# A change to a kernel

A Trainium2 kernel in raw Bass. Each change is traced through the code before it is run; then its result is given, and at the end why.

## The inputs

From the reference program:

~~~python
kernel_name = 'mk_decoder_postln_d1_seqx_r4_d3e54d'
~~~

The reference program's inputs, by name, type and shape:

~~~text
x: float32 [8, 256, 512]
ctx_2048: float32 [8, 256, 512]
L0_attn_Wi: float32 [512, 512]
L0_attn_Wf: float32 [512, 512]
L0_attn_Wg: float32 [512, 512]
L0_attn_w_norm: float32 [512]
L0_attn_Wo: float32 [512, 512]
L0_xattn_w: float32 [512]
L0_xattn_u: float32 [512]
L0_ffn_w_gate_up: float32 [2816, 512]
L0_ffn_w_down: float32 [512, 1408]
~~~

## The kernel

This version passes the check below. Parts that the changes do not touch are left out, as marked.

~~~python
import concourse.bass as bass
from concourse import mybir
from contextlib import ExitStack
F32 = mybir.dt.float32
F32R = mybir.dt.float32r
F16 = mybir.dt.float16
BF16 = mybir.dt.bfloat16
ALU = mybir.AluOpType
ACT = mybir.ActivationFunctionType
AX = mybir.AxisListType
P = 128
BATCHES, T, D, I = 8, 256, 512, 1408
DB = D // P
TB = T // P
# ... lines 15 to 22 left out
NC = len(CHUNKS)
PARTS = [(0, (IB + 1) // 2), ((IB + 1) // 2, IB // 2)]
UP_LOADS = 2 * IB // 2
LOADS = UP_LOADS + DB
RING = 3
# ... lines 28 to 33 stand in the diff
    with ctx:
        def sb(name, shape, dt=F32):
            return ctx.enter_context(nc.sbuf_tensor(name, shape, dt))
        def sem(name):
            return ctx.enter_context(nc.semaphore(name))
        def wait(eng, s, value):
            if not isinstance(value, int) or value > 0:
                eng.wait_ge(s, value)
        def wait_apart(eng, s, value):
            eng.wait_ge(consts_ready, 1)
            eng.wait_ge(s, value)
# ... lines 45 to 50 stand in the diff
        zero_bias = sb("zero_bias", [P, 1])
        gate_bias = sb("gate_bias", [P, 1])
# ... lines 53 to 55 left out
        wo_low = sb("wo_low", [P, DB, D], F32R)
        w_norm_col = sb("w_norm_col", [P, DB])
# ... lines 58 to 65 stand in the diff
        row_scale = sb("row_scale", [P, ROWS])
        row_inv = sb("row_inv", [P, ROWS])
        scale_rows = sb("scale_rows", [P, ROWS * P])
        forget = sb("forget", [P, DB, T])
        x_high = sb("x_high", [P, DB, T], F32R)
        x_low = sb("x_low", [P, DB, T], F32R)
        x_sb = sb("x_sb", [P, TB, D])
        inp = sb("inp", [P, DB, T])
        gate = sb("gate", [P, DB, T])
        xg_high = sb("xg_high", [P, DB, T], F32R)
        xg_low = sb("xg_low", [P, DB, T], F32R)
# ... lines 77 to 81 left out
        mv1 = sb("mv1", [P, TB, 2])
        ve1 = sb("ve1", [P, TB])
# ... lines 84 to 97 stand in the diff
        ve2 = sb("ve2", [P, TB])
        rstd2 = sb("rstd2", [P, TB])
# ... lines 100 to 103 left out
        xqT = sb("xqT", [P, 2, DB, T], BF16)
# ... lines 105 to 119 left out
        turn_ps = ctx.enter_context(nc.psum_tensor("turn_ps", [P, 1024], F32))
        slot_ps = ctx.enter_context(nc.psum_tensor("slot_ps", [P, 2, 1024], F32))
        turn_feat = turn_ps[:, :].rearrange("p (c t) -> p c t", c=DB)
# ... lines 123 to 126 left out
            return slot_ps[:, s, 0:n // 2].bitcast(F16)
# ... lines 128 to 136 stand in the diff
            return blocks(t, h).rearrange("p c t -> p (c t)")
# ... lines 138 to 150 left out
        OUT_PROJ = 3
# ... lines 152 to 158 stand in the diff
        halves = list(staging)
        identity_zeroed = sem("identity_zeroed")
        identity_ready = sem("identity_ready")
        consts_ready = sem("consts_ready")
# ... lines 163 to 165 left out
        f_low = sem("f_low")
# ... lines 167 to 172 stand in the diff
        row_scale_ready = sem("row_scale_ready")
# ... lines 174 to 203 left out
        rstd1_ready = sem("rstd1_ready")
# ... lines 205 to 220 stand in the diff
        y0_ready = sem("y0_ready")
        y_ready = sem("y_ready")
# ... lines 223 to 233 left out
        xq_turned = sem("xq_turned")
# ... lines 235 to 260 left out
        def _(sp):
            def load_xT(b):
                wait(sp, h_ready, b)
                sp.dma_start(forget[:, :, :], xT[b]).then_inc(xT_loaded, 16)
            def load_x(b):
                wait(sp, z1_ready, b * TB)
                sp.dma_start(x_sb[:, :, :], x[b]).then_inc(x_loaded, 16)
            def load_half(k):
                m, half = k
                if m == OUT_PROJ:
                    sp.wait_ge(f_low, half + 1)
                    sp.wait_ge(half_high, half + 1)
# ... lines 273 to 280 stand in the diff
                if q < UP_LOADS:
                    sp.dma_start(ring[:, q % RING, 0:2 * D].rearrange("p (a d) -> p a d", a=2),
                                 w_gate_up[:, 2 * q:2 * q + 2, :]).then_inc(row_loaded[q % RING], 16)
                else:
                    sp.dma_start(ring[:, q % RING, :],
                                 w_down[:, q - UP_LOADS, :]).then_inc(row_loaded[q % RING], 16)
            def load_columns():
                sp.dma_start(w_norm_col[:, :], w_norm).then_inc(cols_loaded, 16)
                sp.dma_start(w_col[:, :], w).then_inc(cols_loaded, 16)
                sp.dma_start(u_col[:, :], u).then_inc(cols_loaded, 16)
            def store_scales(k):
                first, end, loads = SPREADS[k]
                sp.wait_ge(row_scale_ready, loads)
                sp.dma_start(scratch[0, first * P:end * P].rearrange("(r p) -> p r", p=P),
                             row_scale[:, first:end],
                             allow_slow_non_contiguous=True).then_inc(scales_stored[k], 16)
            def spread_scales(k):
                first, end, _ = SPREADS[k]
                sp.wait_ge(scales_stored[k], 16)
# ... lines 300 to 302 left out
            def store(n, b, par):
                sp.wait_ge(y3_ready, n + 1)
                sp.dma_start(out[b, par], y3[:, par, :]).then_inc(out_stored[par], 16)
# ... lines 306 to 359 left out
        def _(pe):
# ... lines 361 to 367 left out
            def project(b, k):
# ... lines 369 to 372 left out
                if isinstance(b, int) and b == 0:
# ... lines 374 to 376 left out
                    else:
                        pe.wait_ge(ig_low, 2 * m)
                if k < 2:
                    wait(pe, z1_ready, b * TB - TB + k + 1)
# ... lines 381 to 388 left out
            def sum_squares(b):
                pe.wait_ge(sq_sum_ready, b + 1)
                if isinstance(b, int) and b == 0:
                    pe.wait_ge(consts_ready, 1)
                wait(pe, z2_ready, 2 * b)
# ... lines 394 to 408 left out
            def turn_keys(b, h):
                pe.wait_ge(x1_ready, b * TB + TB)
                pe.wait_ge(msq_ready, b + 1)
                wait(pe, xq_ready, b)
                for t in range(TB):
                    for c in range(2 * h, 2 * h + 2):
                        last = nc.tensor.transpose(turn_feat[:, c, t * P:(t + 1) * P],
# ... lines 416 to 424 stand in the diff
                        last = nc.tensor.transpose(turn_tok[:, t, c * P:(c + 1) * P],
                                                   num[:, c, t * P:(t + 1) * P], identity[:, :])
                last.then_inc(y_turned, 1)
            def turn_inputs(b):
# ... lines 429 to 435 left out
                last.then_inc(xq_turned, 1)
            def mlp_up(b, par, t, chunks=range(NC)):
                n = b * TB + t
                for c in chunks:
# ... lines 440 to 443 left out
                    if c == 0:
# ... lines 445 to 448 left out
                        wait(pe, hq_ready, 2 * n - 2)
                    elif c == 1:
                        wait(pe, down_read, n - 1)
# ... lines 452 to 634 left out
        def _(act):
            def read_projection(b, k):
# ... lines 637 to 639 left out
                if m == 1:
                    wait(act, x1_ready, b * TB)
                if m == 2:
                    wait(act, sumsq_done, b)
# ... lines 644 to 648 left out
                else:
                    nc.scalar.activation(dst[:, e, :], src, ACT.Silu,
                                         bias=zero_bias[:, :]).then_inc(proj_read, 1)
            def forget_gate(b):
                act.wait_ge(proj_read, b * PROJ + 2)
                nc.scalar.activation(forget[:, :, :], forget[:, :, :], ACT.Identity,
                                     bias=gate_bias[:, :], scale=0.5).then_inc(forget_ready, 1)
            def split_x(b):
                act.wait_ge(xT_loaded, b * 16 + 16)
                wait(act, proj_done, b * PROJ)
                nc.scalar.activation(x_high[:, :, :], forget[:, :, :], ACT.Identity,
                                     bias=zero_bias[:, :]).then_inc(x_high_ready, 1)
            def split_states(b):
                act.wait_ge(xg_ready, b + 1)
                wait(act, wo_done, b * TB)
                nc.scalar.activation(xg_high[:, :, :], inp[:, :, :], ACT.Identity,
                                     bias=zero_bias[:, :]).then_inc(xg_high_ready, 1)
            def split_half(k):
                m, half = k
                act.wait_ge(half_loaded[k], 16)
                if m == OUT_PROJ:
                    act.wait_ge(cols_loaded, 48)
                    for j in range(2):
                        e = 2 * half + j
                        last = nc.scalar.activation(wo_high[:, e, :], staging[k][:, j, :],
                                                    ACT.Identity, bias=zero_bias[:, :],
                                                    scale=w_norm_col[:, e:e + 1])
                else:
                    last = nc.scalar.activation(proj_high[:, m, 2 * half:2 * half + 2, :],
                                                staging[k], ACT.Identity, bias=zero_bias[:, :])
                last.then_inc(half_high, 1)
            def square(b):
# ... lines 681 to 714 stand in the diff
                nc.scalar.activation(z2[:, t, :], x2[:, par, t, :], ACT.Identity,
                                     bias=round_bias[:, :],
                                     scale=x2_inv[:, t:t + 1]).then_inc(x2_rounded, 1)
            def read_inputs(b, par):
                act.wait_ge(xq_turned, b + 1)
                wait(act, mlp_done, (b - 1) * TB * NC)
                nc.scalar.activation(xqT[:, par, :, :], turn_16, ACT.Identity,
                                     bias=half_bias[:, :]).then_inc(xq_ready, 1)
# ... lines 723 to 736 left out
            def read_hidden(n, t, part):
                act.wait_ge(hq_turned, 2 * n + part + 1)
                wait(act, down_done, n)
                first, count = PARTS[part]
                nc.scalar.activation(
                    hqT[:, first:first + count, :].rearrange("p i t -> p (i t)"),
                    part_16((t + 1 + NC) % 2, part), ACT.Identity,
                    bias=half_bias[:, :]).then_inc(hq_ready, 1)
            def keep_rows(q):
# ... lines 746 to 753 left out
                nc.scalar.activation(dst, src, ACT.Identity,
# ... lines 755 to 761 stand in the diff
            def silu_tables():
                nc.scalar.preload_act_table_set("silu_and_others")
            def iteration(b, par):
                n = b * TB
# ... lines 766 to 775 stand in the diff
                round_hidden(n - 1, 1, 0)
# ... lines 777 to 804 left out
            act.wait_ge(consts_ready, 1)
# ... lines 806 to 833 left out
                keep_rows(q)
# ... lines 835 to 845 stand in the diff
            read_projection(1, 2)
# ... lines 847 to 867 left out
            keep_rows(14)
# ... lines 869 to 879 stand in the diff
            silu(0, 0, 0, [0])
# ... lines 881 to 903 left out
            with act.Fori(2, BATCHES - 2, 2) as b:
# ... lines 905 to 914 stand in the diff
            round_hidden(11, 1, 0)
# ... lines 916 to 954 left out
        def _(pool):
            def split_x(b):
                pool.wait_ge(x_high_ready, b + 1)
                nc.gpsimd.tensor_tensor(x_low[:, :, :], forget[:, :, :],
                                        x_high[:, :, :].bitcast(F32),
                                        ALU.subtract).then_inc(x_low_ready, 1)
# ... lines 961 to 968 left out
            def sum_blocks(b):
                pool.wait_ge(sq_ready, b + 1)
                nc.gpsimd.tensor_tensor(sq[:, 0:2, :], sq[:, 0:2, :], sq[:, 2:4, :],
                                        ALU.add).then_inc(sq_pair_ready, 1)
                pool.wait_ge(sq_pair_ready, b + 1)
                nc.gpsimd.tensor_tensor(sq[:, 0, :], sq[:, 0, :], sq[:, 1, :],
                                        ALU.add).then_inc(sq_sum_ready, 1)
            def rms_scale(b):
                pool.wait_ge(msq_ready, b + 1)
                wait(pool, z1_ready, b * TB)
                nc.gpsimd.tensor_tensor(rms[:, :], msq[:, :], minus_half[:, :],
                                        ALU.pow).then_inc(rms_ready, 1)
            def rstd_1(b):
                pool.wait_ge(ve1_ready, b + 1)
# ... lines 983 to 1012 stand in the diff
                nc.gpsimd.tensor_tensor(rstd2[:, :], ve2[:, :], minus_half[:, :],
                                        ALU.pow).then_inc(rstd2_ready, 1)
            def hidden(b, t, chunks=range(NC)):
                n = b * TB + t
                for c in chunks:
# ... lines 1018 to 1021 left out
                    nc.gpsimd.tensor_tensor(hid, hid, gate_buf[:, at:at + width],
                                            ALU.mult).then_inc(hid_ready, 1)
            def residual_3(n, par, t):
                pool.wait_ge(down_read, n + 1)
                nc.gpsimd.tensor_tensor(z3[:, t, :], z3[:, t, :], x2[:, par, t, :],
                                        ALU.add).then_inc(z3_ready, 1)
            def rstd_3(n, t):
                pool.wait_ge(ve3_ready, n + 1)
                wait(pool, y3_ready, n - 1)
                nc.gpsimd.tensor_tensor(rstd3[:, t:t + 1], ve3[:, t:t + 1], minus_half[:, 0:1],
                                        ALU.pow).then_inc(rstd3_ready, 1)
# ... lines 1033 to 1052 stand in the diff
                hidden(b, 1, [1])
                rstd_3(n - 1, 1)
                rms_scale(b + 2)
# ... lines 1056 to 1067 stand in the diff
            nc.gpsimd.affine_select(out=identity[:, :], in_=identity[:, :],
                                    compare_op=ALU.not_equal, fill=1.0, base=0,
# ... lines 1070 to 1073 left out
            pool.wait_ge(consts_ready, 1)
# ... lines 1075 to 1081 left out
            for q in range(6, 9):
# ... lines 1083 to 1098 stand in the diff
            rms_scale(1)
            round_rows(13)
# ... lines 1101 to 1115 stand in the diff
            rstd_2(1)
            rms_scale(2)
# ... lines 1118 to 1122 left out
            with pool.Fori(2, BATCHES - 2, 2) as b:
# ... lines 1124 to 1141 stand in the diff
            hidden(6, 1, [1])
# ... lines 1143 to 1159 left out
        def _(dve):
            def split_half(k):
# ... lines 1162 to 1171 left out
                else:
                    nc.vector.tensor_tensor(proj_low[:, m, d, :], staging[k],
                                            proj_high[:, m, d, :].bitcast(F32),
                                            ALU.subtract).then_inc(
                                                f_low if m == 0 else ig_low, 1)
            def weigh_inputs(b):
                dve.wait_ge(forget_ready, b + 1)
                dve.wait_ge(proj_read, b * PROJ + 4)
                nc.vector.scalar_tensor_tensor(flat(inp), flat(forget), 1.0, flat(inp),
                                               ALU.subtract, ALU.mult).then_inc(inp_ready, 1)
            def recurrence(b):
                dve.wait_ge(inp_ready, b + 1)
                nc.vector.memset(forget[:, :, 0:1], 0.0).then_inc(forget_cut, 1)
                dve.wait_ge(forget_cut, b + 1)
                nc.vector.tensor_tensor_scan(flat(inp), flat(forget), flat(inp), 0.0, ALU.mult,
                                             ALU.subtract).then_inc(h_ready, 1)
            def gating(b):
                dve.wait_ge(h_ready, b + 1)
                dve.wait_ge(proj_read, b * PROJ + 6)
                nc.vector.tensor_tensor(flat(inp), flat(inp), flat(gate),
                                        ALU.mult).then_inc(xg_ready, 1)
            def split_states(b):
                dve.wait_ge(xg_high_ready, b + 1)
                nc.vector.tensor_tensor(flat(xg_low), flat(inp), flat(xg_high).bitcast(F32),
                                        ALU.subtract).then_inc(xg_low_ready, 1)
            def mean_square(b):
                dve.wait_ge(sumsq_done, b + 1)
                wait(dve, rms_ready, b)
                nc.vector.tensor_scalar(msq[:, :], sumsq_ps, 1.0 / D, EPS, ALU.mult,
                                        ALU.add).then_inc(msq_ready, 1)
            def residual_1(b, t):
# ... lines 1203 to 1206 left out
                nc.vector.scalar_tensor_tensor(z1[:, t, :], proj_ps[:, t, :], rms[:, t:t + 1],
                                               x_sb[:, t, :], ALU.mult,
                                               ALU.add).then_inc(z1_ready, 1)
            def layer_norm_1(b):
# ... lines 1211 to 1219 left out
                wait(dve, rstd1_ready, b)
                nc.vector.tensor_scalar(ve1[:, :], mv1[:, :, 1], EPS, None,
                                        ALU.add).then_inc(ve1_ready, 1)
            def normalise_1(b):
                dve.wait_ge(rstd1_ready, b + 1)
                wait(dve, k_turned, 2 * b)
                if isinstance(b, int) and b == 0:
                    dve.wait_ge(ig_low, 4)
                for t in range(TB):
# ... lines 1229 to 1272 stand in the diff
                nc.vector.tensor_tensor(z2[:, t, :], x1[:, t, :], turn_tok[:, t, :],
                                        ALU.subtract).then_inc(z2_ready, 1)
            def layer_norm_2(b):
# ... lines 1276 to 1284 left out
                wait(dve, rstd2_ready, b)
                nc.vector.tensor_scalar(ve2[:, :], mv2[:, :, 1], EPS, None,
                                        ALU.add).then_inc(ve2_ready, 1)
            def normalise_2(b, par):
                dve.wait_ge(rstd2_ready, b + 1)
                wait(dve, z3_ready, (b - 1) * TB)
                for t in range(TB):
                    nc.vector.tensor_scalar(x2[:, par, t, :], z2[:, t, :], mv2[:, t, 0:1],
                                            rstd2[:, t:t + 1], ALU.subtract,
                                            ALU.mult).then_inc(x2_ready, 1)
            def scale_2(b, par):
# ... lines 1296 to 1299 left out
                wait(dve, silu_ready, (b - 1) * TB * NC)
                wait(dve, hid_inv_ready, (b - 1) * TB)
                nc.vector.tensor_scalar(x2_scale[:, par, :], x2_max[:, :], 1.0 / QMAX, QEPS,
                                        ALU.mult, ALU.max).then_inc(x2_scale_ready, 1)
                dve.wait_ge(x2_scale_ready, b + 1)
                nc.vector.reciprocal(x2_inv[:, :], x2_scale[:, par, :]).then_inc(x2_inv_ready, 1)
            def scale_products(b, t, chunks=range(NC)):
                n = b * TB + t
                for c in chunks:
                    at, width = CHUNKS[c]
                    dve.wait_ge(mlp_done, n * NC + c + 1)
                    if c == 0:
                        if isinstance(n, int) and n == 0:
                            dve.wait_ge(scales_spread[0], 16)
                            dve.wait_ge(scales_spread[1], 16)
                        wait(dve, hid_ready, n * NC)
                        wait(dve, hq_turned, 2 * n - 2)
                    s = (t + c) % 2
                    nc.vector.tensor_tensor(gate_buf[:, at:at + width], slot_ps[:, s, 0:width],
                                            scale_rows[:, at:at + width],
                                            ALU.mult).then_inc(gate_scaled, 1)
                    nc.vector.tensor_tensor(hid_buf(t)[:, at:at + width],
                                            slot_ps[:, s, 512:512 + width],
                                            scale_rows[:, I + at:I + at + width],
                                            ALU.mult).then_inc(mlp_read, 1)
            def hidden_max(b, t, c):
                n = b * TB + t
                at, width = CHUNKS[c]
                dve.wait_ge(hid_ready, n * NC + c + 1)
                nc.vector.tensor_reduce(hid_max[:, c:c + 1], hid_buf(t)[:, at:at + width], AX.X,
                                        ALU.max,
                                        apply_absolute_value=True).then_inc(hid_max_ready, 1)
            def hidden_scale(b, par, t):
                n = b * TB + t
                dve.wait_ge(hid_max_ready, n * NC + NC)
                nc.vector.tensor_reduce(hid_top[:, :], hid_max[:, :], AX.X,
                                        ALU.max).then_inc(hid_top_ready, 1)
                dve.wait_ge(hid_top_ready, n + 1)
                nc.vector.tensor_scalar(hid_raw[:, :], hid_top[:, :], x2_scale[:, par, t:t + 1],
                                        None, ALU.mult).then_inc(hid_raw_ready, 1)
                dve.wait_ge(hid_raw_ready, n + 1)
                wait(dve, down_read, n - 1)
                nc.vector.tensor_scalar(hid_scale[:, t:t + 1], hid_raw[:, :], 1.0 / QMAX, QEPS,
                                        ALU.mult, ALU.max).then_inc(hid_scale_ready, 1)
                dve.wait_ge(hid_scale_ready, n + 1)
                nc.vector.reciprocal(hid_rec[:, :], hid_scale[:, t:t + 1]).then_inc(hid_rec_ready, 1)
                dve.wait_ge(hid_rec_ready, n + 1)
                wait(dve, hid_rounded, 2 * n - 2)
                nc.vector.tensor_scalar(hid_inv[:, t:t + 1], hid_rec[:, :],
                                        x2_scale[:, par, t:t + 1], None,
                                        ALU.mult).then_inc(hid_inv_ready, 1)
            def read_down(n, b, t):
                if isinstance(n, int) and n == 0:
                    dve.wait_ge(scales_spread[2], 16)
                dve.wait_ge(down_done, n + 1)
                wait(dve, out_stored[t], b * 16)
                s = (t + NC) % 2
                nc.vector.scalar_tensor_tensor(z3[:, t, :], slot_ps[:, s, 0:D],
                                               hid_scale[:, t:t + 1], scale_rows[:, 2 * I:],
                                               ALU.mult, ALU.mult).then_inc(down_read, 1)
            def layer_norm_3(n, t):
# ... lines 1361 to 1365 left out
                wait(dve, rstd3_ready, n - 1)
                nc.vector.tensor_scalar(ve3[:, t:t + 1], mv3[:, t, 1:2], EPS, None,
                                        ALU.add).then_inc(ve3_ready, 1)
            def normalise_3(n, t):
                dve.wait_ge(rstd3_ready, n + 1)
                nc.vector.tensor_scalar(y3[:, t, :], z3[:, t, :], mv3[:, t, 0:1],
                                        rstd3[:, t:t + 1], ALU.subtract,
                                        ALU.mult).then_inc(y3_ready, 1)
            def weigh_rows(q):
                dve.wait_ge(row_loaded[q % RING], 16 * (q // RING + 1))
                rows, cols = load_rows_of(q)
                nc.vector.tensor_reduce(row_max[:, cols], rows, AX.X, ALU.max,
                                        apply_absolute_value=True).then_inc(row_max_ready, 1)
                dve.wait_ge(row_max_ready, q + 1)
                nc.vector.tensor_scalar(row_scale[:, cols], row_max[:, cols], 1.0 / QMAX, QEPS,
                                        ALU.mult, ALU.max).then_inc(row_scale_ready, 1)
                dve.wait_ge(row_scale_ready, q + 1)
                nc.vector.reciprocal(row_inv[:, cols],
# ... lines 1384 to 1392 stand in the diff
                scale_products(b, 0, [0])
                scale_products(b, 0, [1])
                scale_products(b, 0, [2])
# ... lines 1396 to 1419 stand in the diff
                refine(b + 1, 1)
                gating(b + 2)
                scale_products(b, 1, [1])
# ... lines 1423 to 1426 left out
                scale_products(b, 1, [2])
# ... lines 1428 to 1430 left out
                normalise_3(n - 1, 1)
# ... lines 1432 to 1449 left out
            recurrence(0)
            split_half((OUT_PROJ, 0))
            gating(0)
# ... lines 1453 to 1455 left out
            for q in range(6, 8):
                weigh_rows(q)
            mean_square(0)
            weigh_rows(8)
            residual_1(0, 0)
            residual_1(0, 1)
            layer_norm_1(0)
# ... lines 1463 to 1482 stand in the diff
            residual_2(0, 1)
            weigh_rows(13)
# ... lines 1485 to 1487 left out
            weigh_rows(14)
            normalise_2(0, 0)
            residual_1(1, 1)
            scale_2(0, 0)
# ... lines 1492 to 1507 stand in the diff
            refine(1, 1)
            gating(2)
            residual_2(1, 0)
            residual_2(1, 1)
            hidden_max(0, 0, 0)
            hidden_max(0, 0, 1)
            split_states(2)
            hidden_max(0, 0, 2)
            layer_norm_2(1)
            hidden_scale(0, 0, 0)
            normalise_2(1, 1)
            scale_products(0, 1, [0])
            scale_2(1, 1)
            scale_products(0, 1, [1])
# ... lines 1522 to 1526 left out
            read_down(0, 0, 0)
# ... lines 1528 to 1532 left out
            hidden_max(5, 1, 0)
            hidden_max(5, 1, 1)
            hidden_max(5, 1, 2)
            scale_products(6, 0, [0])
            layer_norm_3(10, 0)
# ... lines 1538 to 1556 stand in the diff
            scale_products(6, 1, [0])
# ... lines 1558 to 1560 left out
            scale_products(6, 1, [1])
            normalise_2(7, 1)
            scale_products(6, 1, [2])
            scale_2(7, 1)
            layer_norm_3(11, 1)
            hidden_max(6, 1, 0)
            hidden_max(6, 1, 1)
            read_down(12, 6, 0)
            hidden_max(6, 1, 2)
# ... lines 1570 to 1635 left out
~~~

## The check

Each version is built for the chip and then run in the instruction-level simulator with its race detector on. The run must end, and the outputs must be finite and agree with the reference within bounds. A version can fail by a data race, a semaphore race, a deadlock, NaN or inf, wrong values, a read of memory that it has not written, or a refusal by the build. The simulator fills memory that was never written with NaN and refuses most reads of bytes that still belong to an earlier tile.

## Change 1, to the kernel above

~~~diff
--- before.py
+++ after.py
@@ -28,6 +28,7 @@
 ROWS = 2 * IB + DB
 SPREADS = [(0, 12, 6), (12, 2 * IB, UP_LOADS), (2 * IB, ROWS, LOADS)]
 PROJ = 6
+U_CAP, U_FREE = 72.0, 16.0
 def decoder_layer(nc, xT, x, cT, wfT, wiT, wgT, w_norm, woT, w, u, w_gate_up, w_down, out,
                   scratch):
     ctx = ExitStack()
@@ -45,6 +46,7 @@
         identity = sb("identity", [P, P])
         identity16 = sb("identity16", [P, P], F16)
         ones = sb("ones", [P, DB])
+        minus_ones = sb("minus_ones", [P, DB])
         minus_half = sb("minus_half", [P, 2])
         round_bias = sb("round_bias", [P, 1])
         half_bias = sb("half_bias", [P, 1])
@@ -58,8 +60,9 @@
         w_col = sb("w_col", [P, DB])
         u_col = sb("u_col", [P, DB])
         decay_col = sb("decay_col", [P, DB])
-        past_bias = sb("past_bias", [P, DB])
-        now_bias = sb("now_bias", [P, DB])
+        u_cap = sb("u_cap", [P, DB])
+        key_bias = sb("key_bias", [P, DB])
+        bonus_col = sb("bonus_col", [P, DB])
         w1q = sb("w1q", [P, DB, 2 * I], BF16)
         w2q = sb("w2q", [P, IB, D], BF16)
         row_max = sb("row_max", [P, ROWS])
@@ -84,14 +87,10 @@
         rstd1 = sb("rstd1", [P, TB])
         x1 = sb("x1", [P, TB, D])
         c_sb = sb("c_sb", [P, DB, T])
-        q_state = sb("q_state", [P, DB * T + 1])
-        p_state = sb("p_state", [P, DB * T + 1])
-        e_now = sb("e_now", [P, DB, T])
+        q_state = sb("q_state", [P, DB, T + 1])
+        p_state = sb("p_state", [P, DB, T + 1])
+        den = sb("den", [P, DB, T])
         num = sb("num", [P, DB, T])
-        e_past = q_state[:, 1:].rearrange("p (c t) -> p c t", c=DB)
-        ev_past = p_state[:, 1:].rearrange("p (c t) -> p c t", c=DB)
-        den = q_state[:, 0:DB * T].rearrange("p (c t) -> p c t", c=DB)
-        rec = e_now
         z2 = num[:, :, :].rearrange("p (t a) c -> p t (a c)", t=TB)
         stats2 = sb("stats2", [P, TB, 6])
         mv2 = sb("mv2", [P, TB, 2])
@@ -128,9 +127,6 @@
         def part_16(s, part):
             n = PARTS[part][1] * P
             return slot_ps[:, s, part * 512:part * 512 + n // 2].bitcast(F16)
-        def half_of(state, h, shift):
-            n = DB // 2 * T
-            return state[:, h * n + shift:(h + 1) * n + shift]
         def blocks(t, h):
             return t[:, h * (DB // 2):(h + 1) * (DB // 2), :]
         def flat_half(t, h):
@@ -152,7 +148,7 @@
         staging = {
             (0, 0): x2[:, 0], (0, 1): x2[:, 1],
             (1, 0): num[:, :, :].rearrange("p (t a) c -> p t (a c)", t=2),
-            (1, 1): e_now[:, :, :].rearrange("p (t a) c -> p t (a c)", t=2),
+            (1, 1): den[:, :, :].rearrange("p (t a) c -> p t (a c)", t=2),
             (2, 0): x1[:, :, :], (2, 1): z3[:, :, :],
             (OUT_PROJ, 0): x2[:, 0], (OUT_PROJ, 1): x2[:, 1],
         }
@@ -167,6 +163,7 @@
         ig_low = sem("ig_low")
         wo_low_ready = sem("wo_low_ready")
         biases_ready = sem("biases_ready")
+        u_capped = sem("u_capped")
         decay_col_ready = sem("decay_col_ready")
         row_loaded = [sem(f"row_loaded{r}") for r in range(RING)]
         row_max_ready = sem("row_max_ready")
@@ -205,16 +202,13 @@
         x1_ready = sem("x1_ready")
         c_loaded = sem("c_loaded")
         k_turned = sem("k_turned")
-        e_past_ready = sem("e_past_ready")
-        e_now_ready = sem("e_now_ready")
-        ev_past_ready = sem("ev_past_ready")
-        ev_now_ready = sem("ev_now_ready")
+        e_ready = sem("e_ready")
+        ev_ready = sem("ev_ready")
         q_ready = sem("q_ready")
         p_ready = sem("p_ready")
-        den_summed = sem("den_summed")
         den_ready = sem("den_ready")
-        num_summed = sem("num_summed")
         num_ready = sem("num_ready")
+        first_ready = sem("first_ready")
         ln_ready = sem("ln_ready")
         rec_ready = sem("rec_ready")
         newton_ready = sem("newton_ready")
@@ -273,8 +267,8 @@
                 sp.dma_start(staging[k], (wfT, wiT, wgT, woT)[m][:, 2 * half:2 * half + 2, :]
                              ).then_inc(half_loaded[k], 16)
             def load_c(b):
-                wait(sp, ev_past_ready, 2 * b)
-                wait(sp, num_ready, 2 * b)
+                wait(sp, ev_ready, 2 * b)
+                wait(sp, first_ready, b)
                 sp.dma_start(c_sb[:, :, :], cT[b]).then_inc(c_loaded, 16)
             def load_rows(q):
                 wait(sp, rows_turned, q - RING + 1)
@@ -416,9 +410,8 @@
                                                    x1[:, t, c * P:(c + 1) * P], identity[:, :])
                 last.then_inc(k_turned, 1)
             def turn_values(b, h):
-                pe.wait_ge(y_ready, 2 * b + h + 1)
-                pe.wait_ge(e_past_ready, 2 * b + 2)
-                pe.wait_ge(e_now_ready, 2 * b + 2)
+                pe.wait_ge(y_ready, 2 * b + 2)
+                pe.wait_ge(first_ready, b + 1)
                 pe.wait_ge(msq_ready, b + 1)
                 for t in range(TB):
                     for c in range(2 * h, 2 * h + 2):
@@ -681,34 +674,21 @@
                 act.wait_ge(xg_ready, b + 1)
                 nc.scalar.activation(sq[:, :, :], inp[:, :, :], ACT.Square,
                                      bias=zero_bias[:, :]).then_inc(sq_ready, 1)
-            def exp_past(b, h):
+            def exponential(b, h):
                 act.wait_ge(k_turned, 2 * b + h + 1)
-                wait(act, y_ready, 2 * b)
                 if isinstance(b, int) and b == 0:
-                    act.wait_ge(ig_low, 4)
                     act.wait_ge(biases_ready, 2)
                 for c in range(2 * h, 2 * h + 2):
-                    last = nc.scalar.activation(e_past[:, c, :], turn_feat[:, c, :], ACT.Exp,
-                                                bias=past_bias[:, c:c + 1])
-                last.then_inc(e_past_ready, 1)
-            def exp_now(b, h):
-                act.wait_ge(k_turned, 2 * b + h + 1)
-                wait(act, y_ready, 2 * b)
-                if isinstance(b, int) and b == 0:
-                    act.wait_ge(ig_low, 4)
-                    act.wait_ge(biases_ready, 2)
-                for c in range(2 * h, 2 * h + 2):
-                    last = nc.scalar.activation(e_now[:, c, :], turn_feat[:, c, :], ACT.Exp,
-                                                bias=now_bias[:, c:c + 1])
-                last.then_inc(e_now_ready, 1)
+                    last = nc.scalar.activation(turn_feat[:, c, :], turn_feat[:, c, :], ACT.Exp,
+                                                bias=key_bias[:, c:c + 1])
+                last.then_inc(e_ready, 1)
             def logarithm(b, h):
                 act.wait_ge(den_ready, 2 * b + h + 1)
-                act.wait_ge(ev_now_ready, 2 * b + h + 1)
-                nc.scalar.activation(blocks(rec, h), blocks(den, h), ACT.Ln,
+                nc.scalar.activation(blocks(turn_feat, h), blocks(den, h), ACT.Ln,
                                      bias=zero_bias[:, :]).then_inc(ln_ready, 1)
             def reciprocal(b, h):
                 act.wait_ge(ln_ready, 2 * b + h + 1)
-                nc.scalar.activation(blocks(rec, h), blocks(rec, h), ACT.Exp,
+                nc.scalar.activation(blocks(turn_feat, h), blocks(turn_feat, h), ACT.Exp,
                                      bias=zero_bias[:, :], scale=-1.0).then_inc(rec_ready, 1)
             def round_2(b, par, t):
                 act.wait_ge(x2_inv_ready, b + 1)
@@ -755,7 +735,10 @@
                                      bias=half_bias[:, :]).then_inc(rows_kept, 1)
             def decay():
                 act.wait_ge(cols_loaded, 48)
+                act.wait_ge(biases_ready, 2)
                 nc.scalar.activation(decay_col[:, :], w_col[:, :], ACT.Exp,
+                                     bias=zero_bias[:, :])
+                nc.scalar.activation(bonus_col[:, :], u_cap[:, :], ACT.Exp,
                                      bias=zero_bias[:, :]).then_inc(decay_col_ready, 1)
             def exp_tables():
                 nc.scalar.preload_act_table_set("natural_log_exp_and_others")
@@ -766,10 +749,8 @@
                 split_x(b + 2)
                 silu(b, par, 0, [0])
                 exp_tables()
-                exp_past(b + 1, 0)
-                exp_past(b + 1, 1)
-                exp_now(b + 1, 0)
-                exp_now(b + 1, 1)
+                exponential(b + 1, 0)
+                exponential(b + 1, 1)
                 silu_tables()
                 read_projection(b + 2, 0)
                 silu(b, par, 0, [1])
@@ -835,11 +816,9 @@
             silu_tables()
             read_projection(1, 0)
             exp_tables()
-            exp_past(0, 0)
-            exp_now(0, 0)
+            exponential(0, 0)
+            exponential(0, 1)
             keep_rows(7)
-            exp_past(0, 1)
-            exp_now(0, 1)
             silu_tables()
             read_projection(1, 1)
             keep_rows(8)
@@ -869,11 +848,9 @@
             read_projection(2, 1)
             read_inputs(0, 0)
             exp_tables()
-            exp_past(1, 0)
-            exp_now(1, 0)
+            exponential(1, 0)
+            exponential(1, 1)
             forget_gate(2)
-            exp_past(1, 1)
-            exp_now(1, 1)
             silu_tables()
             read_projection(2, 2)
             read_projection(2, 3)
@@ -905,10 +882,8 @@
                 iteration(b, 0)
                 iteration(b + 1, 1)
             exp_tables()
-            exp_now(7, 0)
-            exp_past(7, 0)
-            exp_past(7, 1)
-            exp_now(7, 1)
+            exponential(7, 0)
+            exponential(7, 1)
             silu_tables()
             silu(6, 0, 0, [0])
             silu(6, 0, 0, [1])
@@ -983,30 +958,10 @@
                 wait(pool, x1_ready, b * TB)
                 nc.gpsimd.tensor_tensor(rstd1[:, :], ve1[:, :], minus_half[:, :],
                                         ALU.pow).then_inc(rstd1_ready, 1)
-            def past_values(b, h):
-                pool.wait_ge(e_past_ready, 2 * b + h + 1)
-                pool.wait_ge(c_loaded, b * 16 + 16)
-                wait(pool, num_summed, 2 * b)
-                nc.gpsimd.tensor_tensor(blocks(ev_past, h), blocks(e_past, h), blocks(c_sb, h),
-                                        ALU.mult).then_inc(ev_past_ready, 1)
-            def now_values(b, h):
-                pool.wait_ge(e_now_ready, 2 * b + h + 1)
-                pool.wait_ge(c_loaded, b * 16 + 16)
-                wait(pool, xq_turned, b)
-                nc.gpsimd.tensor_tensor(flat_half(num, h), flat_half(e_now, h),
-                                        flat_half(c_sb, h), ALU.mult).then_inc(ev_now_ready, 1)
-            def denominator(b, h):
-                pool.wait_ge(q_ready, 2 * b + h + 1)
-                pool.wait_ge(e_now_ready, 2 * b + h + 1)
-                nc.gpsimd.tensor_tensor(half_of(q_state, h, 0), half_of(q_state, h, 0),
-                                        flat_half(e_now, h), ALU.add).then_inc(den_summed, 1)
-                pool.wait_ge(den_summed, 2 * b + h + 1)
-                nc.gpsimd.tensor_tensor(den[:, 2 * h:2 * h + 2, 0], ones[:, 0:2], ones[:, 0:2],
-                                        ALU.mult).then_inc(den_ready, 1)
-            def newton(b, h):
-                pool.wait_ge(rec_ready, 2 * b + h + 1)
-                nc.gpsimd.tensor_tensor(blocks(den, h), blocks(den, h), blocks(rec, h),
-                                        ALU.mult).then_inc(newton_ready, 1)
+            def first_token(b):
+                pool.wait_ge(p_ready, 2 * b + 2)
+                nc.gpsimd.tensor_tensor(num[:, :, 0], c_sb[:, :, 0], minus_ones[:, :],
+                                        ALU.mult).then_inc(first_ready, 1)
             def rstd_2(b):
                 pool.wait_ge(ve2_ready, b + 1)
                 wait(pool, x2_ready, b * TB)
@@ -1033,20 +988,13 @@
             def iteration(b, par):
                 n = b * TB
                 split_x(b + 2)
-                past_values(b + 1, 0)
                 residual_3(n - 2, 1 - par, 0)
-                now_values(b + 1, 0)
                 hidden(b, 0, [0])
                 hidden(b, 0, [1])
-                past_values(b + 1, 1)
                 rstd_3(n - 2, 0)
                 hidden(b, 0, [2])
-                now_values(b + 1, 1)
-                denominator(b + 1, 0)
-                denominator(b + 1, 1)
+                first_token(b + 1)
                 residual_3(n - 1, 1 - par, 1)
-                newton(b + 1, 0)
-                newton(b + 1, 1)
                 sum_blocks(b + 2)
                 hidden(b, 1, [0])
                 rstd_2(b + 1)
@@ -1056,12 +1004,13 @@
                 hidden(b, 1, [2])
                 rstd_1(b + 2)
             nc.gpsimd.memset(ones[:, :], 1.0)
+            nc.gpsimd.memset(minus_ones[:, :], -1.0)
             nc.gpsimd.memset(minus_half[:, :], -0.5)
             nc.gpsimd.memset(round_bias[:, :], ROUND)
             nc.gpsimd.memset(half_bias[:, :], -HALF)
             nc.gpsimd.memset(gate_bias[:, :], 0.5)
-            nc.gpsimd.memset(q_state[:, 0:1], 0.0)
-            nc.gpsimd.memset(p_state[:, 0:1], 0.0)
+            nc.gpsimd.memset(q_state[:, :, 0], 0.0)
+            nc.gpsimd.memset(p_state[:, :, 0], 0.0)
             nc.gpsimd.memset(zero_bias[:, :], 0.0).then_inc(consts_ready, 1)
             nc.gpsimd.memset(identity[:, :], 0.0).then_inc(identity_zeroed, 1)
             nc.gpsimd.wait_ge(identity_zeroed, 1)
@@ -1083,16 +1032,9 @@
                 round_rows(q)
             rstd_1(0)
             round_rows(9)
-            past_values(0, 0)
-            past_values(0, 1)
-            now_values(0, 0)
-            denominator(0, 0)
-            denominator(0, 1)
-            now_values(0, 1)
             round_rows(10)
-            newton(0, 0)
+            first_token(0)
             round_rows(11)
-            newton(0, 1)
             round_rows(12)
             sum_blocks(1)
             split_x(2)
@@ -1101,15 +1043,8 @@
             rstd_2(0)
             round_rows(14)
             rstd_1(1)
-            past_values(1, 0)
-            now_values(1, 0)
-            past_values(1, 1)
-            now_values(1, 1)
-            denominator(1, 0)
-            denominator(1, 1)
             hidden(0, 0, [0])
-            newton(1, 0)
-            newton(1, 1)
+            first_token(1)
             hidden(0, 0, [1])
             hidden(0, 0, [2])
             sum_blocks(2)
@@ -1124,18 +1059,11 @@
                 iteration(b, 0)
                 iteration(b + 1, 1)
             residual_3(10, 1, 0)
-            now_values(7, 0)
-            past_values(7, 0)
             rstd_3(10, 0)
-            past_values(7, 1)
             hidden(6, 0, [0])
             hidden(6, 0, [1])
-            now_values(7, 1)
             hidden(6, 0, [2])
-            denominator(7, 0)
-            denominator(7, 1)
-            newton(7, 0)
-            newton(7, 1)
+            first_token(7)
             hidden(6, 1, [0])
             residual_3(11, 1, 1)
             rstd_2(7)
@@ -1229,44 +1157,61 @@
                     nc.vector.tensor_scalar(x1[:, t, :], z1[:, t, :], mv1[:, t, 0:1],
                                             rstd1[:, t:t + 1], ALU.subtract,
                                             ALU.mult).then_inc(x1_ready, 1)
+            def past_values(b, h):
+                dve.wait_ge(e_ready, 2 * b + h + 1)
+                dve.wait_ge(c_loaded, b * 16 + 16)
+                wait(dve, xq_turned, b)
+                if isinstance(b, int) and b == 0:
+                    dve.wait_ge(ig_low, 4)
+                nc.vector.tensor_tensor(flat_half(num, h), flat_half(turn_feat, h),
+                                        flat_half(c_sb, h), ALU.mult).then_inc(ev_ready, 1)
             def sum_weights(b, h):
                 if isinstance(b, int) and b == 0:
                     dve.wait_ge(decay_col_ready, 1)
                     dve.wait_ge(consts_ready, 1)
-                dve.wait_ge(ev_past_ready, 2 * b + h + 1)
+                dve.wait_ge(e_ready, 2 * b + h + 1)
                 for c in range(2 * h, 2 * h + 2):
                     last = nc.vector.tensor_tensor_scan(
-                        e_past[:, c, :], decay_col[:, c:c + 1].to_broadcast([P, T]),
-                        e_past[:, c, :], 0.0, ALU.mult, ALU.add)
+                        q_state[:, c, 1:], decay_col[:, c:c + 1].to_broadcast([P, T]),
+                        turn_feat[:, c, :], 0.0, ALU.mult, ALU.add)
                 last.then_inc(q_ready, 1)
+            def denominator(b, h):
+                dve.wait_ge(q_ready, 2 * b + h + 1)
+                for c in range(2 * h, 2 * h + 2):
+                    last = nc.vector.scalar_tensor_tensor(
+                        den[:, c, :], turn_feat[:, c, :], bonus_col[:, c:c + 1],
+                        q_state[:, c, 0:T], ALU.mult, ALU.add)
+                last.then_inc(den_ready, 1)
             def sum_values(b, h):
-                if isinstance(b, int) and b == 0:
-                    dve.wait_ge(decay_col_ready, 1)
-                    dve.wait_ge(consts_ready, 1)
-                dve.wait_ge(ev_past_ready, 2 * b + h + 1)
+                dve.wait_ge(ev_ready, 2 * b + h + 1)
                 for c in range(2 * h, 2 * h + 2):
                     last = nc.vector.tensor_tensor_scan(
-                        ev_past[:, c, :], decay_col[:, c:c + 1].to_broadcast([P, T]),
-                        ev_past[:, c, :], 0.0, ALU.mult, ALU.add)
+                        p_state[:, c, 1:], decay_col[:, c:c + 1].to_broadcast([P, T]),
+                        num[:, c, :], 0.0, ALU.mult, ALU.add)
                 last.then_inc(p_ready, 1)
             def numerator(b, h):
                 dve.wait_ge(p_ready, 2 * b + h + 1)
-                dve.wait_ge(ev_now_ready, 2 * b + h + 1)
-                nc.vector.tensor_tensor(flat_half(num, h), half_of(p_state, h, 0),
-                                        flat_half(num, h), ALU.add).then_inc(num_summed, 1)
-                dve.wait_ge(num_summed, 2 * b + h + 1)
-                nc.vector.tensor_copy(blocks(num, h)[:, :, 0:1],
-                                      blocks(c_sb, h)[:, :, 0:1]).then_inc(num_ready, 1)
+                for c in range(2 * h, 2 * h + 2):
+                    last = nc.vector.scalar_tensor_tensor(
+                        num[:, c, 1:], num[:, c, 1:], bonus_col[:, c:c + 1],
+                        p_state[:, c, 1:T], ALU.mult, ALU.add)
+                last.then_inc(num_ready, 1)
+            def newton(b, h):
+                dve.wait_ge(rec_ready, 2 * b + h + 1)
+                nc.vector.tensor_tensor(flat_half(den, h), flat_half(den, h),
+                                        flat_half(turn_feat, h),
+                                        ALU.mult).then_inc(newton_ready, 1)
             def divide(b, h):
-                dve.wait_ge(rec_ready, 2 * b + h + 1)
+                dve.wait_ge(newton_ready, 2 * b + h + 1)
                 dve.wait_ge(num_ready, 2 * b + h + 1)
-                nc.vector.tensor_tensor(flat_half(num, h), flat_half(num, h), flat_half(rec, h),
+                nc.vector.tensor_tensor(blocks(turn_feat, h)[:, :, 1:], blocks(num, h)[:, :, 1:],
+                                        blocks(turn_feat, h)[:, :, 1:],
                                         ALU.mult).then_inc(y0_ready, 1)
             def refine(b, h):
                 dve.wait_ge(y0_ready, 2 * b + h + 1)
                 dve.wait_ge(newton_ready, 2 * b + h + 1)
-                nc.vector.scalar_tensor_tensor(flat_half(num, h), half_of(q_state, h, 0), 2.0,
-                                               flat_half(num, h), ALU.subtract,
+                nc.vector.scalar_tensor_tensor(blocks(num, h)[:, :, 1:], blocks(den, h)[:, :, 1:],
+                                               2.0, blocks(turn_feat, h)[:, :, 1:], ALU.subtract,
                                                ALU.mult).then_inc(y_ready, 1)
             def residual_2(b, t):
                 dve.wait_ge(y_turned, 2 * b + 2)
@@ -1384,9 +1329,12 @@
                                      row_scale[:, cols]).then_inc(row_inv_ready, 1)
             def biases():
                 dve.wait_ge(cols_loaded, 48)
-                nc.vector.tensor_scalar(past_bias[:, :], u_col[:, :], 0.0, -1.0, ALU.max,
-                                        ALU.mult).then_inc(biases_ready, 1)
-                nc.vector.tensor_scalar(now_bias[:, :], u_col[:, :], 0.0, None,
+                nc.vector.tensor_scalar(u_cap[:, :], u_col[:, :], U_CAP, None,
+                                        ALU.min).then_inc(biases_ready, 1)
+                nc.vector.tensor_scalar(key_bias[:, :], u_col[:, :], U_CAP, -1.0, ALU.min,
+                                        ALU.mult).then_inc(u_capped, 1)
+                dve.wait_ge(u_capped, 1)
+                nc.vector.tensor_scalar(key_bias[:, :], key_bias[:, :], U_FREE, 0.0, ALU.add,
                                         ALU.min).then_inc(biases_ready, 1)
             def iteration(b, par):
                 n = b * TB
@@ -1396,24 +1344,30 @@
                 hidden_max(b - 1, 1, 0)
                 hidden_max(b - 1, 1, 1)
                 hidden_max(b - 1, 1, 2)
-                sum_values(b + 1, 0)
                 hidden_scale(b - 1, 1 - par, 1)
-                numerator(b + 1, 0)
+                past_values(b + 1, 0)
+                sum_weights(b + 1, 0)
                 hidden_max(b, 0, 0)
                 layer_norm_3(n - 2, 0)
                 hidden_max(b, 0, 1)
-                sum_weights(b + 1, 0)
+                denominator(b + 1, 0)
+                past_values(b + 1, 1)
                 sum_weights(b + 1, 1)
                 hidden_max(b, 0, 2)
                 normalise_3(n - 2, 0)
+                denominator(b + 1, 1)
+                hidden_scale(b, par, 0)
+                sum_values(b + 1, 0)
                 sum_values(b + 1, 1)
-                hidden_scale(b, par, 0)
+                numerator(b + 1, 0)
                 numerator(b + 1, 1)
                 weigh_inputs(b + 2)
                 recurrence(b + 2)
                 read_down(n - 1, b - 1, 1)
+                newton(b + 1, 0)
+                scale_products(b, 1, [0])
+                newton(b + 1, 1)
                 divide(b + 1, 0)
-                scale_products(b, 1, [0])
                 divide(b + 1, 1)
                 layer_norm_3(n - 1, 1)
                 refine(b + 1, 0)
@@ -1463,20 +1417,26 @@
             normalise_1(0)
             for q in range(9, 11):
                 weigh_rows(q)
+            past_values(0, 0)
+            sum_weights(0, 0)
+            past_values(0, 1)
+            denominator(0, 0)
+            sum_weights(0, 1)
+            weigh_rows(11)
+            denominator(0, 1)
             sum_values(0, 0)
-            sum_weights(0, 0)
-            sum_weights(0, 1)
             sum_values(0, 1)
-            weigh_rows(11)
+            weigh_rows(12)
             numerator(0, 0)
-            weigh_rows(12)
             numerator(0, 1)
             weigh_inputs(1)
+            newton(0, 0)
+            newton(0, 1)
+            recurrence(1)
             divide(0, 0)
-            recurrence(1)
+            divide(0, 1)
+            gating(1)
             refine(0, 0)
-            gating(1)
-            divide(0, 1)
             refine(0, 1)
             split_states(1)
             residual_2(0, 0)
@@ -1492,16 +1452,22 @@
             layer_norm_1(1)
             normalise_1(1)
             scale_products(0, 0, [0])
+            past_values(1, 0)
+            sum_weights(1, 0)
+            denominator(1, 0)
+            scale_products(0, 0, [1])
+            past_values(1, 1)
+            sum_weights(1, 1)
+            denominator(1, 1)
+            scale_products(0, 0, [2])
             sum_values(1, 0)
-            sum_weights(1, 0)
+            sum_values(1, 1)
             numerator(1, 0)
-            scale_products(0, 0, [1])
-            sum_weights(1, 1)
-            sum_values(1, 1)
             weigh_inputs(2)
             numerator(1, 1)
-            scale_products(0, 0, [2])
             recurrence(2)
+            newton(1, 0)
+            newton(1, 1)
             divide(1, 0)
             divide(1, 1)
             refine(1, 0)
@@ -1538,19 +1504,25 @@
             scale_products(6, 0, [1])
             hidden_scale(5, 1, 1)
             scale_products(6, 0, [2])
+            past_values(7, 0)
+            sum_weights(7, 0)
+            past_values(7, 1)
+            hidden_max(6, 0, 0)
+            denominator(7, 0)
+            sum_weights(7, 1)
+            denominator(7, 1)
+            hidden_max(6, 0, 1)
+            hidden_max(6, 0, 2)
+            normalise_3(10, 0)
+            hidden_scale(6, 0, 0)
             sum_values(7, 0)
             sum_values(7, 1)
             numerator(7, 0)
-            hidden_max(6, 0, 0)
-            sum_weights(7, 0)
-            sum_weights(7, 1)
-            hidden_max(6, 0, 1)
-            hidden_max(6, 0, 2)
             numerator(7, 1)
-            normalise_3(10, 0)
-            hidden_scale(6, 0, 0)
+            newton(7, 0)
+            newton(7, 1)
+            read_down(11, 5, 1)
             divide(7, 0)
-            read_down(11, 5, 1)
             divide(7, 1)
             refine(7, 0)
             refine(7, 1)
~~~

### Trace

1. Hunks in order.
- New constants `U_CAP`, `U_FREE` and new tile `minus_ones`.
- `u_cap`, `key_bias`, `bonus_col` replace the two biases.
- `q_state` and `p_state` become [P,4,257]; `den` is a tile of its own in place of `e_now`; `half_of` goes.
- Staging (1,1) is now `den`.
- Semaphores: `u_capped`, `e_ready`, `ev_ready`, `first_ready` are added; six are removed.
- `load_c` waits on `ev_ready` 2b and `first_ready` b.
- `turn_values` waits on `y_ready` 2b+2 and `first_ready` b+1.
- ACT `exponential`, `logarithm` and `reciprocal` write PSUM `turn_feat`; `decay` adds `bonus_col`.
- The ACT schedules change.
- POOL loses four helpers and gains `first_token`, with new memsets and schedules.
- DVE gains `past_values`, `denominator` and `newton`; scans, `numerator`, `divide`, `refine`, `biases` and schedules are rewritten.

2. PSUM layout. `turn_ps` is 1024 fp32, two banks. `turn_feat` block c is 256 columns, so half 0 (c=0,1) is bank 0 and half 1 is bank 1. `turn_tok[:, t, :]` is defined in lines left out; its use `[:, t, c*P:(c+1)*P]` gives 512 columns per t. The Trainium skill, "PSUM — Partial Sum Buffer", states that two engines on one bank and quadrant collide, reads included, so each half needs a single chain of owners.

3. Chain for half h of batch b.
- PE `turn_keys` leads to ACT `exponential` through `k_turned` 2b+h+1.
- DVE `past_values` and `sum_weights` both wait on `e_ready` 2b+h+1.
- `denominator` waits on `q_ready`, which follows both scans on the in-order DVE queue.
- ACT `logarithm` overwrites `turn_feat` after `den_ready` 2b+h+1.

Does the log overwrite the exponentials while `past_values` still reads them? The old `ev_now_ready` wait is gone. In every printed schedule `past_values(b,h)` is issued before `sum_weights(b,h)`, and `denominator` sits behind a `q_ready` wait. For b=0: past(0,0), sum(0,0), past(0,1), den(0,0), sum(0,1), den(0,1). For b=1, the loop and b=7 the same holds. DVE is a strict FIFO, and the reader finished two instructions earlier, so `den_ready` covers it.
Then `reciprocal` waits on `ln_ready`, `newton` on `rec_ready`, `divide` on `newton_ready`, and `refine` on `y0_ready`. The bank is handed over at each step by a semaphore.

4. PE `turn_values(b,h)` writes both t, hence both banks. It now waits `y_ready` 2b+2, the second `refine`, which is the last read of `turn_feat`. For b=0 that is 2, for b=7 it is 16; `refine` increments twice per batch, and the count matches. `first_ready` b+1 covers `num[:, :, 0]`.

5. The removed `wait(act, y_ready, 2 * b)` in the exponentials. It protected SBUF `e_past` and `e_now`, which no longer exist. The new target is `turn_feat`, just written by PE. `turn_keys(b)` waits `xq_ready` b, which is `read_inputs(b-1)`, the last reader of `turn_16` and downstream of `residual_2(b-1)`. The removed `ig_low` wait reappears in `past_values` for b=0, covering staging (1,0), which is `num`. Staging (1,1) is `den`, first written by `denominator(0,0)`, later on DVE than that wait. The ACT read of the staging precedes the DVE low split by data dependence on `proj_high`; that wait is in lines left out.

6. `num`, alias `z2`. `past_values` writes after `wait(dve, xq_turned, b)`, the wait carried over from `now_values`. `sum_values` reads after `ev_ready`. `numerator` rewrites columns 1: after `p_ready` 2b+h+1. `first_token` writes column 0 of all four blocks after `p_ready` 2b+2, so both scans have read it. From then on `numerator`, `divide` and `refine` touch `num` only at `1:`, so the bytes are disjoint from the POOL write. `refine` overwrites `num` after `y0_ready`, when `divide` has read it.

7. `q_state`, `p_state`, `den` across batches. `sum_weights(b+1)` overwrites what `denominator(b)` read; many semaphore-gated DVE instructions lie between. `denominator(b+1)` overwrites `den`, last read by ACT `logarithm(b)` and DVE `refine(b)`; `newton(b)` waited on `rec_ready`, downstream of the log. `newton` itself writes `den` after that same wait. Column 0 of `q_state` is memset by POOL before the `consts_ready` increment, and `sum_weights(0,h)` waits on it. Each Q7 core keeps its own partitions in order, so the final memset covers the earlier ones. `minus_ones` is written and read on POOL in the same partitions, with `pool.wait_ge(consts_ready, 1)` between.

8. `c_sb`. `load_c(b)` waits `ev_ready` 2b and `first_ready` b, its two readers in batch b-1. `first_token(b)` has no `c_loaded` wait, but `p_ready` follows `ev_ready`, which follows `dve.wait_ge(c_loaded, b * 16 + 16)`. The order is transitive.

9. Biases. `biases_ready` gets two increments, from `u_cap` and from the final `key_bias`; the in-place rewrite waits `u_capped`. All waits are for 2, the total, so no wait is ambiguous. `decay` now waits on DVE `biases`, which needs only `cols_loaded` 48 and what precedes it on DVE; the call positions are left out. `decay_col_ready` moves to the second activation, behind the first on the ACT FIFO. `bonus_col` is read after `sum_weights(0,0)` waited on it.

10. Deadlock. POOL `first_token(b+1)` needs `sum_values(b+1,1)`. In the loop DVE precedes it with `hidden_max(b,0,0..2)`, `layer_norm_3(n-2,0)` and `normalise_3(n-2,0)`; their POOL producers `hidden(b,0,*)`, `residual_3` and `rstd_3(n-2,0)` all stand before `first_token`. For b=1 POOL issues `hidden(0,0,[0])`, then `first_token(1)`. DVE reaches `sum_values(1,1)` after `scale_products(0,0,[2])`, which waits `mlp_done` 3, and `hid_ready` only for c==0 with value 0, skipped. For b=0, DVE passes `weigh_rows(11)` and needs load 11, which by `rows_turned` q-2 depends on row 8, rounded before `first_token(0)`; `weigh_rows(12)` comes after the scans. For b=7 the producers again precede. ACT's `exponential` now has fewer waits. DVE needs `e_ready` and `rec_ready` at about the places where it needed their POOL derivatives; the ACT and PE positions of log, `turn_keys` and slot waits are left out.

11. Operands. ACT in place on PSUM writes fp32. `past_values`, the weight scan, `denominator`, `newton` and `refine` each take one PSUM input. `divide` has one PSUM input and a PSUM fp32 output. POOL's `first_token` touches SBUF only. All operands start at partition 0. `flat_half` applies to `num`, `den`, `c_sb`, `turn_feat`, all contiguous in (c t); the 257-wide states are indexed per block.

12. Values. With kb = min(16 - min(u,72), 0) and e = exp(k+kb), den = e·exp(u) + q[t-1] and num = e·c·exp(u) + p[t-1]. The old form was exp(k+min(u,0)) for now and exp(k-max(u,0)) for past; the ratio now/past is exp(u) in both, and the common factor cancels. `q_state[:, c, 0:T]` and `p_state[:, c, 1:T]` both give the state through t-1. `refine` yields (den·rec - 2)·y0 = -y as before, so token 0 as -c matches the old result with den=1, num=c. For u up to 16 the terms grow at most by exp(16) on a normalised key, within fp32. Column 0 of den is positive, so its log is finite.

13. Weighing. No fault follows from the printed lines. The riskiest new access is `logarithm` overwriting PSUM read by `past_values` without its own wait, closed by `act.wait_ge(den_ready, 2 * b + h + 1)` with DVE order; next is a cycle through omitted schedule lines. The forecast is a pass.

Verdict before the run: it passes the check (chance of passing: 72 in 100).

### Result

The version passed the check. It also gave the right result on a Trainium2 chip.

## Why change 1 passed

A near version failed with a data race:

~~~text
RaceCondition: Single-core race (core 0)
WRITE(turn_ps) without proper synchronization with prior op READ(turn_ps) which is DVE instruction #87, but this WRITE is only synchronized with DVE instructions through #83.
Prior Instruction I-3819 : DVE TensorTensor wait:S[rec_ready]>=1 out=[dt.float32@den_set:[[1024, 128], [1, 512]]] in=[dt.float32@den_set:[[1024, 128], [1, 512]], dt.float32@turn_ps_set:[[1024, 128], [1, 512]]] op=AluOpType.mult  update:S[newton_ready]++1
[cut]
~~~

From that version to this one (the hunks that bear on the fault; 3 others are left out):

~~~diff
--- before.py
+++ after.py
@@ -1201,5 +1203,5 @@
                                         ALU.mult).then_inc(newton_ready, 1)
             def divide(b, h):
-                dve.wait_ge(rec_ready, 2 * b + h + 1)
+                dve.wait_ge(newton_ready, 2 * b + h + 1)
                 dve.wait_ge(num_ready, 2 * b + h + 1)
                 nc.vector.tensor_tensor(blocks(turn_feat, h)[:, :, 1:], blocks(num, h)[:, :, 1:],
@@ -1364,7 +1366,7 @@
                 read_down(n - 1, b - 1, 1)
                 newton(b + 1, 0)
-                divide(b + 1, 0)
                 scale_products(b, 1, [0])
                 newton(b + 1, 1)
+                divide(b + 1, 0)
                 divide(b + 1, 1)
                 layer_norm_3(n - 1, 1)
@@ -1430,10 +1432,10 @@
             weigh_inputs(1)
             newton(0, 0)
+            newton(0, 1)
+            recurrence(1)
             divide(0, 0)
-            recurrence(1)
+            divide(0, 1)
+            gating(1)
             refine(0, 0)
-            gating(1)
-            newton(0, 1)
-            divide(0, 1)
             refine(0, 1)
             split_states(1)
@@ -1466,6 +1468,6 @@
             recurrence(2)
             newton(1, 0)
+            newton(1, 1)
             divide(1, 0)
-            newton(1, 1)
             divide(1, 1)
             refine(1, 0)
@@ -1519,7 +1521,7 @@
             numerator(7, 1)
             newton(7, 0)
+            newton(7, 1)
+            read_down(11, 5, 1)
             divide(7, 0)
-            read_down(11, 5, 1)
-            newton(7, 1)
             divide(7, 1)
             refine(7, 0)
~~~

The weakest place is `turn_feat`, which `newton` reads and `divide` then overwrites in place: `divide` has `blocks(turn_feat, h)[:, :, 1:]` as its output. Both run on DVE. The line that orders them is `dve.wait_ge(newton_ready, 2 * b + h + 1)` in `divide`.

The near version waited on `rec_ready` there, which orders `divide` after ACT's `reciprocal` only. The message names the prior READ of `turn_ps`: I-3819, with `wait:S[rec_ready]>=1`, output `den_set` and `update:S[newton_ready]++1`, which is `newton(0, 0)`. The writer is cut off, but the numbers fit `divide(0, 0)`, the next call in that schedule. Counting back from #87 over `weigh_inputs(1)` (one instruction) and `numerator(0, 1)` (two), #83 is the last instruction of `numerator(0, 0)`, which raises the `num_ready` that `divide(0, 0)` waits on. The message puts the read at DVE instruction #87 and the write's synchronization at #83.

The rule comes from the message: on DVE a write must be synchronized, by a wait or an explicit drain, with an earlier read of the same bytes even on the same engine, and their order in the queue alone does not count. The Trainium skill, "VectorE: DVE Perf Modes", measures a stale same-engine read-after-write and does not say whether write-after-read fails; the near version on a chip is not run.

In the original kernel `divide` wrote `num` and only read `rec`, so `rec_ready` sufficed. The schedule hunks put other work between each `newton` and its `divide`; whether that alone would clear the race is not run.

The trace in hindsight. Step 3 decided it: it listed `divide` waiting on `newton_ready`, though without marking this as the guard of the in-place write. Step 13 ranked `logarithm` as riskiest, while the near version broke at `divide`.

Step 3 closed the `logarithm` doubt with "DVE is a strict FIFO", and that ground holds there. `logarithm` waits on `den_ready`, raised by a DVE instruction that stands after `past_values` in the queue, and the message counts synchronization with DVE instructions "through #83", so a wait on one instruction covers those before it. What queue order does not replace is the wait itself. "the reader finished two instructions earlier" is a miscount: for b=1, h=0, three instructions (two scans, one `denominator` block) stand between it and the one that increments `den_ready`.

Step 7 gave a weak ground for `q_state`: that "many semaphore-gated DVE instructions lie between" is not enough under this rule. What orders `sum_weights(b+1, h)` after `denominator(b, h)` is that DVE has by then waited, in `newton(b, h)`, on `rec_ready`, which is downstream of `den_ready` through `ln_ready`.

Steps 2, 5, 9 and 10 rested on left-out lines; the pass settles those doubts for the run.

To carry over. When a change makes an instruction write in place over a buffer that an earlier instruction on the same engine reads, check that the writer waits on the reader's own semaphore, or one downstream of it, or that an explicit drain stands between the two, and that it does not wait only on the semaphore of the buffer's producer.
